# A change to a kernel

A Trainium2 kernel in raw Bass. Each change is traced through the code before it is run; then its result is given, and at the end why.

## The inputs

The reference program's inputs, by name, type and shape:

~~~text
x: float32 [2048, 512]
adj: float32 [2048, 2048]
L1_gnn_W: float32 [8, 512, 64]
L1_gnn_a1: float32 [8, 64]
L1_gnn_a2: float32 [8, 64]
L1_gnn_W1: float32 [256, 512]
L1_gnn_b1: float32 [256]
L1_gnn_W2: float32 [128, 256]
L1_gnn_b2: float32 [128]
L1_gnn_W3: float32 [256, 128]
L1_gnn_b3: float32 [256]
L1_gnn_W4: float32 [512, 256]
L1_gnn_b4: float32 [512]
~~~

## The kernel

This version passes the check below. Parts that the changes do not touch are left out, as marked.

~~~python
from contextlib import ExitStack, nullcontext
import concourse.bass as bass
from concourse import mybir
F32 = mybir.dt.float32
F32R = mybir.dt.float32r
U8 = mybir.dt.uint8
ALU = mybir.AluOpType
ACT = mybir.ActivationFunctionType
AX_X = mybir.AxisListType.X
P = 128
N = 2048
F = 512
T = N // P
H = 8
HD = F // H
HE = HD + 1
# ... lines 17 to 19 left out
SLOTS = 4
# ... lines 21 to 41 left out
def skewed(eng, count, stages, pause=None):
# ... lines 43 to 79 left out
def smooth_features(nc, bank, G, rows, rows_loaded, x, adj, adj_t):
    with ExitStack() as ctx:
        def sb(name, shape, dt=F32):
            return ctx.enter_context(nc.sbuf_tensor(name, shape, dt))
        def sem(name):
            return ctx.enter_context(nc.semaphore(name))
# ... lines 86 to 116 left out
        summed = sem("l0_summed")
# ... lines 118 to 131 left out
        with nc.Block() as block:
# ... lines 133 to 154 left out
            def _(v):
# ... lines 156 to 202 left out
                def invert(i, b):
# ... lines 204 to 221 left out
                    def product():
                        v.wait_ge(inv_chain, c + 4)
                        v.wait_ge(h_ready, i + 1)
                        v.tensor_scalar(hdinv[:, i, :], dinv[:, i, :], 0.5, None, ALU.mult).then_inc(inv_chain, 1)
                        x_parts(i, b, i)
                    return first, square, correct, last, product
                def step(turn, slot, before):
                    half_a, half_b, degree, guard = add_rows(turn, slot)
                    if before:
                        first, square, correct, last, product = invert(SLOTS * turn + slot - 1, (slot + 1) % 2)
                    half_a()
                    if before:
                        first()
                    half_b()
                    if before:
                        square()
                    degree()
                    if before:
                        correct()
                    guard()
                    if before:
                        last()
                        product()
# ... lines 245 to 319 left out
            def _(pe):
                pe.sem_inc(slot_free, 2)
                def products(s, b, g, first, last):
                    pe.wait_ge(lo_ready, s + 1)
                    pe.wait_ge(x_ready, s + 1)
                    for k in range(G8):
                        if first and g == 1:
                            pe.wait_ge(g_done, k + 1)
                        cols = slice(k * P, (k + 1) * P)
                        mm = split_product(pe, bank[k][:], s_hi[:, b, cols], s_lo[:, b, cols],
# ... lines 330 to 343 left out
def spread_and_project(nc, bank, G, rows, rows_loaded, x1, mask, wh, e, ident, x, adj_t, w, a1, a2, e_rows,
                       dst_top, x1_store):
    with ExitStack() as ctx:
        def sb(name, shape, dt=F32):
            return ctx.enter_context(nc.sbuf_tensor(name, shape, dt))
        def sem(name):
            return ctx.enter_context(nc.semaphore(name))
# ... lines 351 to 406 left out
        with nc.Block() as block:
            @block.sync
            def _(sp):
# ... lines 410 to 413 left out
                for n, a in enumerate((a1, a2)):
                    row = a.rearrange("h d -> (h d)").rearrange("(o f) -> o f", o=1)
                    sp.dma_start(a_b[:, n, :], row.to_broadcast([P, F])).then_inc(w_loaded, 16)
# ... lines 417 to 429 left out
            def _(a):
                def cut_hi(g, turns):
                    with a.Fori(*turns) as j:
                        for r in range(SLOTS):
                            a.wait_ge(rows_loaded[r], 16 * (T // SLOTS * (1 + g) + j) + 16)
                            a.wait_ge(slot_free, T * g + SLOTS * j + r + 1)
                            a.activation(a_hi[:, r % 2, :], rows[:, r, :], ACT.Copy).then_inc(hi_ready, 1)
                def roots(g):
                    half = slice(G8 * g, G8 * (g + 1))
                    a.wait_ge(var_ready, g + 1)
                    a.activation(root[:, half], var[:, half], ACT.Sqrt).then_inc(ln_root, 1)
# ... lines 441 to 444 left out
                def cut_turned(t, b):
                    a.wait_ge(turned, t + 3)
                    a.wait_ge(wh_summed, t + 1)
                    a.activation(g_hi[:, b, :], bank[b][:], ACT.Copy).then_inc(t_hi_ready, 1)
                def normalise(t, b):
                    a.wait_ge(turned, t + 1)
                    a.activation(h2[:, b, :], x1[:, t, :], ACT.Relu, bias=nmr[:, bass.ds(t, 1)],
                                 scale=rstd[:, bass.ds(t, 1)]).then_inc(h_ready, 1)
                def take_wh(t, b):
                    a.wait_ge(wh_summed, t + 3)
                    a.activation(wh[:, t, :, 0:HD], per_head(bank[2 + b][:]), ACT.Copy).then_inc(wh_ready, 1)
                a.sem_inc(wh_ready, 2)
# ... lines 457 to 464 left out
            def _(p):
                p.sem_inc(prod_ready, 1)
                def products(t, b):
                    p.wait_ge(wh_ready, t + 3)
                    p.wait_ge(e_ready, 2 * t + 2)
                    for n in range(2):
                        p.tensor_tensor(per_head(prod[:, b, n, :]), wh[:, t, :, 0:HD], per_head(a_b[:, n, :]),
                                        ALU.mult).then_inc(prod_ready, 1)
                skewed(p, T, ((products, 0),))
            @block.vector
            def _(v):
                v.memset(wh[:, :, :, HD:HE], 1.0)
                def cut(g, j, r):
# ... lines 478 to 481 left out
                    v.tensor_tensor(g_lo[:, b, :], G[:, i, :], g_hi[:, b, :].bitcast(F32),
                                    ALU.subtract).then_inc(g_ready, 1)
                    v.wait_ge(hi_ready, s + 1)
                    v.tensor_tensor(a_lo[:, b, :], rows[:, r, :], a_hi[:, b, :].bitcast(F32),
                                    ALU.subtract).then_inc(lo_ready, 1)
                    v.tensor_scalar(mask[:, i, g * GW:(g + 1) * GW], rows[:, r, :], 0.0, None,
                                    ALU.is_gt).then_inc(mask_done, 1)
                def add_y(g):
                    for k in range(G8):
                        n = G8 * g + k
                        v.wait_ge(acc_done, n + 1)
                        v.tensor_tensor(x1[:, n, :], bank[k][:], x1[:, n, :], ALU.add).then_inc(x1_done, 1)
# ... lines 494 to 496 left out
                def variances(g):
                    half = slice(G8 * g, G8 * (g + 1))
# ... lines 499 to 502 left out
                    v.tensor_scalar(var[:, half], mv[:, half, 1], EPS, None, ALU.add).then_inc(var_ready, 1)
                def norms(g):
                    half = slice(G8 * g, G8 * (g + 1))
                    v.wait_ge(ln_root, g + 1)
                    refine_rsqrt(v, ln_chain, 5 * g, var[:, half], root[:, half], rstd[:, half], tmp[:, half])
                    v.scalar_tensor_tensor(out=nmr[:, half], in0=mv[:, half, 0], scalar=-1.0,
                                           in1=rstd[:, half], op0=ALU.mult, op1=ALU.mult
# ... lines 510 to 525 left out
                for r in range(SLOTS):
                    cut(1, 2, r)
                    if r == 0:
                        v.wait_ge(w_chain, 1)
                        v.tensor_tensor(w_lo[:], w_rows, w_hi[:].bitcast(F32), ALU.subtract).then_inc(w_ready, 1)
# ... lines 531 to 534 left out
                def cut_turned(t, b):
                    v.wait_ge(t_hi_ready, t + 1)
                    v.tensor_tensor(g_lo[:, b, :], bank[b][:], g_hi[:, b, :].bitcast(F32),
                                    ALU.subtract).then_inc(t_lo_ready, 1)
                def reduce_e(t, b):
                    for n in range(2):
                        v.wait_ge(prod_ready, 2 * t + n + 2)
                        v.tensor_reduce(e[:, t, n * H:(n + 1) * H], per_head(prod[:, b, n, :]),
                                        AX_X, ALU.add).then_inc(e_ready, 1)
# ... lines 544 to 549 left out
                v.sem_inc(e_ready, 4)
# ... lines 551 to 563 left out
                v.tensor_copy(top_w[:], top[:].to_broadcast([2 * H, P])).then_inc(top_ready, 1)
# ... lines 565 to 567 left out
            def _(pe):
                pe.sem_inc(slot_free, 2)
                def products(s, b, g, first, last):
                    pe.wait_ge(g_ready, s + 1)
                    pe.wait_ge(lo_ready, s + 1)
                    for k in range(G8):
                        if first and g == 1:
                            pe.wait_ge(x1_done, k + 1)
                        cols = slice(k * P, (k + 1) * P)
                        mm = split_product(pe, bank[k][:], a_hi[:, b, cols], a_lo[:, b, cols],
                                           g_hi[:, b, :], g_lo[:, b, :], first)
                        if last:
                            mm.then_inc(acc_done, 1)
                    if not last:
                        mm.then_inc(slot_free, 1)
                for g in range(2):
# ... lines 584 to 588 left out
                    if g == 0:
                        pe.wait_ge(acc_done, G8)
                        pe.sem_inc(slot_free, 1)
                def turn(t, b):
                    pe.wait_ge(h_ready, t + 1)
                    for k in range(KC):
                        cols = slice(k * P, (k + 1) * P)
                        mm = pe.transpose(bank[b][:, cols], h2[:, b, cols], ident[:])
                    mm.then_inc(turned, 1)
                def project(t, b):
                    pe.wait_ge(t_lo_ready, t + 1)
                    pe.wait_ge(wh_ready, t + 1)
                    for k in range(KC):
                        cols = slice(k * P, (k + 1) * P)
                        mm = split_product(pe, bank[2 + b][:], g_hi[:, b, cols], g_lo[:, b, cols],
                                           w_hi[:, k, :], w_lo[:, k, :], k == 0)
                    mm.then_inc(wh_summed, 1)
                pe.wait_ge(x1_done, G8 + 4)
                pe.wait_ge(w_ready, 1)
                pe.sem_inc(turned, 2)
                pe.sem_inc(wh_summed, 2)
                skewed(pe, T, ((turn, 0), (project, 1)))
                for t in range(T):
                    if t % 4 == 0:
                        pe.wait_ge(e_ready, 2 * t + 8 + 4)
                    mm = pe.transpose(bank[4 + t // 4][0:2 * H, (t % 4) * P:(t % 4 + 1) * P], e[:, t, :], ident[:])
                    if t % 4 == 3:
                        mm.then_inc(e_turned, 1)
                pe.wait_ge(top_ready, 6)
                pe.matmul(bank[0][:, 0:2 * H], top_w[:], ident[0:2 * H, 0:2 * H], start=True, stop=True
                          ).then_inc(top_spread, 1)
def attend(nc, bank, wh, e, mask, e_rows, dst_top, wh_store):
    with ExitStack() as ctx:
        def sb(name, shape, dt=F32):
            return ctx.enter_context(nc.sbuf_tensor(name, shape, dt))
        def sem(name):
            return ctx.enter_context(nc.semaphore(name))
# ... lines 626 to 651 stand in the diff
        second_whole_ready = sem("l4_second_whole_ready")
        second_hi = sem("l4_second_hi")
        second_lo = sem("l4_second_lo")
        whole_ready = sem("l4_whole_ready")
        part_hi = sem("l4_part_hi")
        part_lo = sem("l4_part_lo")
        q_ready = sem("l4_q_ready")
        q_done = sem("l4_q_done")
        m_ready = sem("l4_m_ready")
# ... lines 661 to 713 stand in the diff
                v.tensor_tensor(args[1][:], s_n, top_t, ALU.add).then_inc(chain, 1)
                v.tensor_scalar(neg_d[:], d_m, -1.0, None, ALU.mult).then_inc(chain, 1)
                v.wait_ge(chain, 2)
                v.tensor_scalar(args[2][:], args[1][:], 1.0 - SLOPE, 0.0, ALU.mult, ALU.min).then_inc(args_ready, 1)
                v.wait_ge(args_ready, 2)
# ... lines 719 to 763 stand in the diff
                a.wait_ge(args_ready, 2)
# ... lines 765 to 879 stand in the diff
                    for pair_slot in range(2):
# ... lines 881 to 895 stand in the diff
    with ExitStack() as ctx:
        def sb(name, shape, dt=F32):
            return ctx.enter_context(nc.sbuf_tensor(name, shape, dt))
        def sem(name):
            return ctx.enter_context(nc.semaphore(name))
        rows = sb("l6_rows", [P, N])
        shut = sb("l6_shut", [P, N])
        dst = sb("l6_dst", [P, N])
        z = sb("l6_z", [P, N])
        probs = sb("l6_probs", [P, N])
        probs_t = sb("l6_probs_t", [P, T, P])
        top = sb("l6_top", [P, 1])
        sums = sb("l6_sums", [P, T, H, HE])
        wh_loaded = sem("l6_wh_loaded")
        rows_loaded = sem("l6_rows_loaded")
        dst_loaded = sem("l6_dst_loaded")
        masked = sem("l6_masked")
        scored = sem("l6_scored")
        exp_done = sem("l6_exp_done")
        turned = sem("l6_turned")
        copied = sem("l6_copied")
        summed = sem("l6_summed")
        kept = sem("l6_kept")
        def units(eng, body):
            with eng.Fori(0, T) as t:
                for h in range(H):
                    body(t, H * t + h, h)
        with nc.Block() as block:
            @block.sync
            def _(sp):
                with if_set(sp, retry):
                    sp.dma_start(wh[:].rearrange("p t h e -> p t (h e)"),
                                 wh_store.rearrange("(t p) f -> p t f", p=P)).then_inc(wh_loaded, 16)
                    def load(t, unit, h):
                        sp.wait_ge(kept, unit + 1)
                        if h == 0:
                            sp.dma_start(rows[:], adj[bass.ds(t * P, P), :]).then_inc(rows_loaded, 16)
                        sp.dma_start(dst[:], e_rows[H + h:H + h + 1, :].to_broadcast([P, N])).then_inc(dst_loaded, 16)
                    units(sp, load)
            @block.vector
            def _(v):
                with if_set(v, retry):
                    v.sem_inc(kept, 1)
                    def score(t, unit, h):
                        if h == 0:
# ... lines 941 to 943 left out
                            v.tensor_scalar(shut[:], rows[:], -NEG, NEG, ALU.mult, ALU.add).then_inc(masked, 1)
                            v.wait_ge(masked, 2 * t + 2)
                        v.wait_ge(dst_loaded, 16 * unit + 16)
                        v.tensor_scalar(z[:], dst[:], e[:, bass.ds(t, 1), h], None, ALU.add).then_inc(scored, 1)
                        v.wait_ge(scored, 6 * unit + 1)
                        v.scalar_tensor_tensor(out=z[:], in0=z[:], scalar=SLOPE, in1=z[:], op0=ALU.mult,
                                               op1=ALU.max).then_inc(scored, 1)
                        v.wait_ge(scored, 6 * unit + 2)
                        v.tensor_tensor(z[:], z[:], rows[:], ALU.mult).then_inc(scored, 1)
                        v.wait_ge(scored, 6 * unit + 3)
                        v.tensor_tensor(z[:], z[:], shut[:], ALU.add).then_inc(scored, 1)
# ... lines 955 to 957 left out
                        v.tensor_scalar(z[:], z[:], top[:], None, ALU.subtract).then_inc(scored, 1)
# ... lines 959 to 962 left out
                        v.wait_ge(summed, unit + 1)
                        v.tensor_copy(sums[:, bass.ds(t, 1), h, :].rearrange("p o e -> p (o e)"),
                                      bank[4][:, 0:HE]).then_inc(kept, 1)
                    units(v, score)
                    v.wait_ge(kept, T * H + 1)
                    v.tensor_copy(wh[:], sums[:]).then_inc(masked, 1)
# ... lines 969 to 976 left out
            def _(pe):
                with if_set(pe, retry):
                    pe.wait_ge(wh_loaded, 16)
                    def average(t, unit, h):
                        pe.wait_ge(exp_done, unit + 1)
                        for k in range(4):
                            for b in range(4):
                                m = 4 * k + b
                                mm = pe.transpose(bank[k][:, b * P:(b + 1) * P], probs[:, m * P:(m + 1) * P], ident[:])
                            mm.then_inc(turned, 1)
                        pe.wait_ge(copied, 4 * unit + 4)
                        for m in range(T):
                            mm = pe.matmul(bank[4][:, 0:HE], probs_t[:, m, :], wh[:, m, h, :], start=m == 0,
                                           stop=m == T - 1)
                        mm.then_inc(summed, 1)
                    units(pe, average)
def feed_forward(nc, bank, wh, ident, retry, again, x1_store, w1_t, b1, w2_t, b2, w3_t, b3, w4_t, b4, out):
    tag = "l7" if again else "l5"
    only_if = retry if again else None
    F1, F2, F3 = w1_t.shape[1], w2_t.shape[1], w3_t.shape[1]
    K1, K3 = F1 // P, F3 // P
    TC = 4
    CW = TC * P
    with ExitStack() as ctx:
        def sb(name, shape, dt=F32):
            return ctx.enter_context(nc.sbuf_tensor(name, shape, dt))
        def sem(name):
            return ctx.enter_context(nc.semaphore(name))
# ... lines 1005 to 1026 left out
        ROW_BANKS = (7, 4)
# ... lines 1028 to 1049 left out
        zs = wh[:].rearrange("p t h e -> p (t h) e")
        NCH = T // TC
        with nc.Block() as block:
            @block.sync
            def _(sp):
                with if_set(sp, only_if):
                    for dst, src in ((w1_s, w1_t.rearrange("(k p) f -> p k f", p=P)),
# ... lines 1057 to 1059 left out
                        sp.dma_start(dst[:], src).then_inc(w_loaded, 16)
                    sp.dma_start(b4_s[:, 0, :], b4.rearrange("(o f) -> o f", o=1).to_broadcast([P, F])
                                 ).then_inc(w_loaded, 16)
                    def rows(c):
                        return bass.ds(c * CW, CW)
# ... lines 1065 to 1069 left out
                    def store(c, b):
                        step = 1 if c == NCH - 1 else TC
                        for t in range(0, TC, step):
                            sp.wait_ge(out_ready, TC * c + t + step + 2)
                            done = sp.dma_start(out[(c * TC + t) * P:(c * TC + t + step) * P, :].rearrange(
                                "(t p) f -> p t f", p=P), res[:, b, t:t + step, :])
                            done.then_inc(last_stored[t] if step == 1 else stored[b], 16)
# ... lines 1077 to 1086 left out
            def _(v):
                with if_set(v, only_if):
                    enc_z = enc[:].rearrange("p t (h d) -> p (t h) d", h=H)
                    v.tensor_scalar(share[:], zs[:, :, HD:HE], TINY, None, ALU.max).then_inc(share_ready, 1)
# ... lines 1091 to 1093 left out
                    def elu(c):
                        halves = [slice((2 * c + k) * TC * H // 2, (2 * c + k + 1) * TC * H // 2) for k in range(2)]
                        here = [slice(k * TC * H // 2, (k + 1) * TC * H // 2) for k in range(2)]
                        for k in range(2):
                            z = zs[:, halves[k], 0:HD]
                            v.tensor_tensor(z, z, share[:, halves[k], :].to_broadcast([P, TC * H // 2, HD]),
                                            ALU.mult).then_inc(averaged, 1)
# ... lines 1101 to 1106 left out
                        for k in range(2):
                            v.tensor_scalar(enc_z[:, here[k], :], zs[:, halves[k], 0:HD], 0.0, -1.0, ALU.max,
                                            ALU.add).then_inc(pos_ready, 1)
                        for k in range(2):
                            v.wait_ge(exp_ready, 2 * c + k + 1)
                            v.wait_ge(pos_ready, 2 * c + k + 1)
                            v.tensor_tensor(enc_z[:, here[k], :], enc_z[:, here[k], :], neg[:, here[k], :],
                                            ALU.add).then_inc(enc_ready, 1)
                    def take_turned(c, ks):
                        for k in ks:
                            v.wait_ge(enc_t_hi_ready, KC * c + k + 1)
                            v.tensor_tensor(enc_t_lo[:, c % 2, k, :], bank[k % 2][:],
                                            enc_t_hi[:, c % 2, k, :].bitcast(F32), ALU.subtract
                                            ).then_inc(enc_t_ready, 1)
                    def finish(c):
                        b = c % 2
                        for t in range(TC):
                            v.wait_ge(rows_done, TC * c + t + 1)
                            v.tensor_tensor(res[:, b, t, :], bank[ROW_BANKS[t % 2]][:], res[:, b, t, :], ALU.add
                                            ).then_inc(out_ready, 1)
# ... lines 1127 to 1151 left out
            def _(a):
                with if_set(a, only_if):
                    def exp(c):
                        for k in range(2):
                            half = neg[:, k * TC * H // 2:(k + 1) * TC * H // 2, :]
# ... lines 1157 to 1170 left out
                    for c in range(NCH):
                        more = c + 1 < NCH
# ... lines 1173 to 1195 left out
            def _(pe):
                with if_set(pe, only_if):
                    def turn(c, ks):
                        pe.wait_ge(enc_ready, 2 * c + 2)
                        for k in ks:
                            if KC * c + k >= 2:
                                pe.wait_ge(enc_t_ready, KC * c + k - 1)
                            for t in range(TC):
                                mm = pe.transpose(bank[k % 2][:, t * P:(t + 1) * P], enc[:, t, k * P:(k + 1) * P],
# ... lines 1205 to 1213 left out
                    for c in range(NCH):
                        more = c + 1 < NCH
                        pe.wait_ge(enc_t_ready, KC * c + KC)
                        for m in range(K1):
                            for k in range(KC):
                                rows_of = slice(m * P, (m + 1) * P)
                                mm = split_product(pe, bank[2 + m][:], w1_hi[:, k, rows_of], w1_lo[:, k, rows_of],
# ... lines 1221 to 1223 left out
                        for k in range(K1):
                            pe.wait_ge(act_ready, 5 * c + k + 1)
                            mm = pe.matmul(bank[4][:], w2_s[:, k, :], o1[:, k, :], start=k == 0, stop=k == K1 - 1)
# ... lines 1227 to 1238 left out
                        for t in range(TC):
                            pe.wait_ge(out_ready, TC * c + t + 1)
                            for k in range(K3):
                                mm = pe.matmul(bank[ROW_BANKS[t % 2]][:], o3[:, k, t * P:(t + 1) * P], w4_s[:, k, :],
                                               start=k == 0, stop=k == K3 - 1)
                            mm.then_inc(rows_done, 1)
def build(nc, x, adj, adj_t, w, a1, a2, w1_t, b1, w2_t, b2, w3_t, b3, w4_t, b4, out):
# ... lines 1246 to 1248 left out
    with ExitStack() as ctx:
        def sb(name, shape, dt=F32, within=ctx):
            return within.enter_context(nc.sbuf_tensor(name, shape, dt))
        bank = [ctx.enter_context(nc.psum_tensor(f"bank{k}", [P, 512], F32)) for k in range(8)]
# ... lines 1253 to 1261 left out
        mask = sb("mask", [P, T, N], U8)
        wh = sb("wh", [P, T, H, HE])
# ... lines 1264 to 1291 left out
~~~

## The check

Each version is built for the chip and then run in the instruction-level simulator with its race detector on. The run must end, and the outputs must be finite and agree with the reference within bounds. A version can fail by a data race, a semaphore race, a deadlock, NaN or inf, wrong values, a read of memory that it has not written, or a refusal by the build. The simulator fills memory that was never written with NaN and refuses most reads of bytes that still belong to an earlier tile.

## Change 1, to the kernel above

~~~diff
--- before.py
+++ after.py
@@ -626,26 +626,32 @@
         GT = 4
         QW = GT * P
         QUAD = 4
-        NQ = T // QUAD
+        MR = 2 * QUAD
         PW = 4 * HE
         A_HI, C_HI, C_LO, A_LO = (slice(k * HE, (k + 1) * HE) for k in range(4))
         BOTH_C = slice(HE, 3 * HE)
+        Q_BANKS = ((0, 1, 2, 3), (2, 3, 4, 5))
+        M_BANKS = (4, 5, 0, 1)
+        S_BANKS = (6, 7)
         fac = {f: sb(f"fac_{f}", [P, T, H]) for f in "ABCD"}
         neg_d = sb("l4_neg_d", [P, T, H])
         args = [sb(f"l4_args{k}", [P, T, H]) for k in range(3)]
-        src = sb("l4_src", [P, 2, 2, QW])
-        q = sb("l4_q", [P, 2 * QUAD, QW], F32R)
-        m_r = sb("l4_mask", [P, 2 * QUAD, QW], F32R)
+        src = sb("l4_src", [P, 2, QW])
+        q = sb("l4_q", [P, T, QW], F32R)
+        m_r = sb("l4_mask", [P, MR, QW], F32R)
         parts = sb("l4_parts", [P, 2, 2, T, PW], F32R)
         whole = sb("l4_whole", [P, T, HE])
-        o = sb("l4_o", [P, 2, 3, GT, PW])
-        first_whole = o[:].rearrange("p a b c d -> p (a b c d)")[:, 0:4 * T * HE].rearrange(
-            "p (k t e) -> p k t e", k=4, t=T)
+        o_q = [sb(f"l4_o_q{hh}", [P, GT, PW]) for hh in range(2)]
+        o_m = sb("l4_o_m", [P, GT, PW])
+        def as_whole(tile):
+            return tile[:].rearrange("p g w -> p (g w)").rearrange("p (t e) -> p t e", t=T)
+        first_whole = [as_whole(tile) for tile in (o_q[0], o_q[1], o_m)] + [whole[:]]
         wh_stored = sem("l4_wh_stored")
         chain = sem("l4_chain")
         args_ready = sem("l4_args_ready")
         fac_ready = sem("l4_fac_ready")
         src_loaded = [sem(f"l4_src_loaded{b}") for b in range(2)]
+        src_filled = sem("l4_src_filled")
         first_whole_ready = sem("l4_first_whole_ready")
         first_hi = sem("l4_first_hi")
         first_lo = sem("l4_first_lo")
@@ -661,53 +667,64 @@
         m_done = sem("l4_m_done")
         q_bank_free = sem("l4_q_bank_free")
         m_bank_free = sem("l4_m_bank_free")
-        scaled = sem("l4_scaled")
-        o_free = sem("l4_o_free")
+        summed = sem("l4_summed")
         held = sem("l4_held")
-        SRC_EARLY = 2 * 2 * T
-        AHEAD = 2 * GT
         LAST = 4 * (H // 2) - 1
-        STEPS = 6
+        HALF = 7
+        STEPS = 13
         def rounds(eng, hp, body):
             with eng.Fori(0, 2) as k:
                 for b in range(2):
                     body(4 * hp + 2 * k + b, k, b)
-        def combine(eng, r, tiles, b, hp):
-            two = slice(2 * hp, 2 * hp + 2)
-            over_q = o[:, b, 0:2, :, :].rearrange("p h t e -> p t h e")
-            over_m = o[:, b, 2, :, :].rearrange("p t (h e) -> p t h e", h=2)
-            a_sum, c_sum, m_sum = over_q[:, :, :, A_HI], over_q[:, :, :, C_HI], over_m[:, :, :, 0:HE]
-            def step(n, out, in0, in1, op):
-                if n:
-                    eng.wait_ge(scaled, STEPS * r + n)
-                    eng.sem_inc(held, 1)
-                eng.tensor_tensor(out, in0, in1, op).then_inc(scaled, 1)
-            def factor(f):
-                return fac[f][:, tiles, two].unsqueeze(3).to_broadcast([P, GT, 2, HE])
-            eng.wait_ge(q_bank_free, GT * (2 * r + 3))
-            step(0, a_sum, a_sum, over_q[:, :, :, A_LO], ALU.add)
-            step(1, a_sum, a_sum, factor("B"), ALU.mult)
-            step(2, c_sum, c_sum, over_q[:, :, :, C_LO], ALU.add)
-            eng.wait_ge(m_bank_free, GT * (r + 2))
-            step(3, m_sum, m_sum, over_m[:, :, :, HE:2 * HE], ALU.add)
-            step(4, m_sum, m_sum, c_sum, ALU.subtract)
-            step(5, m_sum, m_sum, factor("D"), ALU.mult)
-            eng.wait_ge(scaled, STEPS * r + 6)
-            eng.sem_inc(held, 1)
-            eng.tensor_tensor(wh[:, tiles, two, :], a_sum, m_sum, ALU.add).then_inc(o_free, 1)
+        def combine(eng, r, tiles, hp):
+            over_m = o_m[:].rearrange("p t (h e) -> p t h e", h=2)
+            m_hi, m_lo = over_m[:, :, :, 0:HE], over_m[:, :, :, HE:2 * HE]
+            def follow(n):
+                eng.wait_ge(summed, STEPS * (r + 1) + n)
+                eng.sem_inc(held, 1)
+            def factor(f, hh):
+                h = 2 * hp + hh
+                return fac[f][:, tiles, h:h + 1].to_broadcast([P, GT, HE])
+            def chosen(hh, n):
+                of = o_q[hh]
+                eng.wait_ge(q_bank_free, GT * (2 * r + hh + 2))
+                eng.tensor_tensor(of[:, :, C_HI], of[:, :, C_HI], of[:, :, C_LO], ALU.add).then_inc(summed, 1)
+                eng.tensor_tensor(of[:, :, A_HI], of[:, :, A_HI], of[:, :, A_LO], ALU.add).then_inc(summed, 1)
+                follow(n + 2)
+                eng.tensor_tensor(of[:, :, A_HI], of[:, :, A_HI], factor("B", hh), ALU.mult).then_inc(summed, 1)
+            def finish(hh, n):
+                of = o_q[hh]
+                eng.tensor_tensor(m_hi[:, :, hh, :], m_hi[:, :, hh, :], of[:, :, C_HI],
+                                  ALU.subtract).then_inc(summed, 1)
+                follow(n + 1)
+                eng.tensor_tensor(m_hi[:, :, hh, :], m_hi[:, :, hh, :], factor("D", hh),
+                                  ALU.mult).then_inc(summed, 1)
+                follow(n + 2)
+                eng.tensor_tensor(wh[:, tiles, 2 * hp + hh, :], of[:, :, A_HI], m_hi[:, :, hh, :],
+                                  ALU.add).then_inc(summed, 1)
+            def first_head():
+                chosen(0, 0)
+                eng.wait_ge(m_bank_free, GT * (r + 2))
+                eng.tensor_tensor(m_hi, m_hi, m_lo, ALU.add).then_inc(summed, 1)
+                follow(HALF - 3)
+                finish(0, HALF - 3)
+            def second_head():
+                chosen(1, HALF)
+                follow(STEPS - 3)
+                finish(1, STEPS - 3)
+            return first_head, second_head
         with nc.Block() as block:
             @block.sync
             def _(sp):
                 for hp in range(H // 2):
                     def load(r, k, b, hp=hp):
-                        sp.wait_ge(q_ready, 2 * T * r + 2 * T)
                         for hh in range(2):
+                            sp.wait_ge(src_filled, 2 * r + hh + 1)
                             row = e_rows[2 * hp + hh:2 * hp + hh + 1, bass.ds(2 * QW * k + QW * b, QW)]
-                            sp.dma_start(src[:, b, hh, :], row.to_broadcast([P, QW])).then_inc(src_loaded[b], 16)
+                            sp.dma_start(src[:, hh, :], row.to_broadcast([P, QW])).then_inc(src_loaded[hh], 16)
                     rounds(sp, hp, load)
             @block.vector
             def _(v):
-                v.sem_inc(q_ready, SRC_EARLY)
                 s_n, d_m = e[:, :, 0:H], e[:, :, H:2 * H]
                 top_t = dst_top[:].to_broadcast([P, T, H])
                 v.tensor_tensor(args[0][:], d_m, top_t, ALU.subtract).then_inc(args_ready, 1)
@@ -719,45 +736,62 @@
                 v.tensor_scalar(args[1][:], args[1][:], SLOPE - 1.0, 0.0, ALU.mult, ALU.min).then_inc(args_ready, 1)
                 for n in range(2):
                     v.wait_ge(fac_ready, n + 1)
-                    v.tensor_tensor(first_whole[:, n, :, :], wh[:, :, 0, :],
+                    v.tensor_tensor(first_whole[n], wh[:, :, 0, :],
                                     fac["AC"[n]][:, :, 0:1].to_broadcast([P, T, HE]),
                                     ALU.mult).then_inc(first_whole_ready, 1)
                 for n in range(2):
                     v.wait_ge(first_hi, n + 1)
-                    v.tensor_tensor(parts[:, 0, 0, :, (A_LO, C_LO)[n]], first_whole[:, n, :, :],
+                    v.tensor_tensor(parts[:, 0, 0, :, (A_LO, C_LO)[n]], first_whole[n],
                                     parts[:, 0, 0, :, (A_HI, C_HI)[n]].bitcast(F32),
                                     ALU.subtract).then_inc(first_lo, 1)
                 for hp in range(H // 2):
                     def choose(r, k, b, hp=hp):
                         cols = bass.ds(2 * QW * k + QW * b, QW)
                         for hh in range(2):
-                            h = 2 * hp + hh
+                            h, u = 2 * hp + hh, 2 * r + hh
                             for i in range(T):
-                                if (i // QUAD + 2) % NQ != NQ - 1:
-                                    v.wait_ge(q_done, QUAD * (2 * NQ * r + NQ * hh) + i + 1)
-                                elif i % QUAD == 0:
-                                    v.wait_ge(q_done, QUAD * (2 * NQ * r + NQ * hh) + i + QUAD)
-                                if i == 0 and hh == 0:
-                                    v.wait_ge(src_loaded[b], 32 * (2 * hp + k) + 32)
-                                v.scalar_tensor_tensor(out=q[:, i % (2 * QUAD), :], in0=src[:, b, hh, :],
+                                if i < T - QUAD:
+                                    v.wait_ge(q_done, T * u + i + 1)
+                                elif i == T - QUAD:
+                                    v.wait_ge(q_done, T * u + T)
+                                if i == 0:
+                                    v.wait_ge(src_filled, u + 3)
+                                v.scalar_tensor_tensor(out=q[:, i, :], in0=bank[S_BANKS[hh]][:],
                                                        scalar=neg_d[:, i, h:h + 1], in1=mask[:, i, cols],
                                                        op0=ALU.is_ge, op1=ALU.mult).then_inc(q_ready, 1)
                     rounds(v, hp, choose)
-                v.wait_ge(o_free, 2 + LAST)
-                combine(v, LAST, slice(T - GT, T), LAST % 2, H // 2 - 1)
+                for head in combine(v, LAST, slice(T - GT, T), H // 2 - 1):
+                    head()
             @block.scalar
             def _(a):
                 a.sem_inc(q_bank_free, GT)
                 a.sem_inc(m_bank_free, GT)
+                a.sem_inc(src_filled, 2)
+                def fill_src(r, hh, again=True):
+                    if again:
+                        a.wait_ge(q_ready, T * (2 * (r - 1) + hh + 1))
+                    a.wait_ge(src_loaded[hh], 16 * r + 16)
+                    a.activation(bank[S_BANKS[hh]][:], src[:, hh, :], ACT.Copy).then_inc(src_filled, 1)
                 def take_mask(r, quad, cols):
-                    a.wait_ge(m_done, GT * (NQ * r + quad + 1))
-                    for i in range(QUAD):
-                        a.activation(m_r[:, quad % 2 * QUAD + i, :], mask[:, QUAD * quad + i, cols],
-                                     ACT.Copy).then_inc(m_ready, 1)
-                def take_q_sums(r, b, hh):
+                    for i in range(QUAD * quad, QUAD * quad + QUAD):
+                        if i >= MR:
+                            a.wait_ge(m_done, T * r + T + i - MR + 1)
+                        elif i < T - QUAD - MR:
+                            a.wait_ge(m_done, T * r + i + MR + 1)
+                        elif i == T - QUAD - MR:
+                            a.wait_ge(m_done, T * r + T)
+                        a.activation(m_r[:, i % MR, :], mask[:, i, cols], ACT.Copy).then_inc(m_ready, 1)
+                def take_q_sums(r, hh):
+                    a.wait_ge(summed, STEPS * r + (HALF, STEPS)[hh])
                     for t in range(GT):
-                        a.wait_ge(q_done, AHEAD + GT * (2 * NQ * r + NQ * hh + NQ - 1) + t + 1)
-                        a.activation(o[:, b, hh, t, :], bank[t][:, 0:PW], ACT.Copy).then_inc(q_bank_free, 1)
+                        a.wait_ge(q_done, T * (2 * r + hh) + 2 * T - GT + t + 1)
+                        a.activation(o_q[hh][:, t, :], bank[Q_BANKS[hh][t]][:, 0:PW], ACT.Copy
+                                     ).then_inc(q_bank_free, 1)
+                def take_m_sums(r):
+                    a.wait_ge(summed, STEPS * r + STEPS)
+                    for t in range(GT):
+                        a.wait_ge(m_done, T * r + 2 * T - GT + t + 1)
+                        a.activation(o_m[:, t, :], bank[M_BANKS[t]][:, 0:PW], ACT.Copy).then_inc(m_bank_free, 1)
                 a.wait_ge(args_ready, 1)
                 a.activation(fac["A"][:], args[0][:], ACT.Exp).then_inc(fac_ready, 1)
                 a.activation(fac["C"][:], args[0][:], ACT.Exp, scale=SLOPE).then_inc(fac_ready, 1)
@@ -765,115 +799,136 @@
                 a.activation(fac["B"][:], args[2][:], ACT.Exp).then_inc(fac_ready, 1)
                 a.wait_ge(args_ready, 3)
                 a.activation(fac["D"][:], args[1][:], ACT.Exp).then_inc(fac_ready, 1)
+                for hh in range(2):
+                    fill_src(0, hh, False)
                 for n in range(2):
                     a.wait_ge(first_whole_ready, n + 1)
-                    a.activation(parts[:, 0, 0, :, (A_HI, C_HI)[n]], first_whole[:, n, :, :],
+                    a.activation(parts[:, 0, 0, :, (A_HI, C_HI)[n]], first_whole[n],
                                  ACT.Copy).then_inc(first_hi, 1)
-                take_mask(0, 0, slice(0, QW))
                 for n in range(2):
                     a.wait_ge(second_whole_ready, n + 1)
-                    a.activation(parts[:, 0, 1, :, (C_HI, A_HI)[n]], first_whole[:, 2 + n, :, :],
+                    a.activation(parts[:, 0, 1, :, (C_HI, A_HI)[n]], first_whole[2 + n],
                                  ACT.Copy).then_inc(second_hi, 1)
+                take_mask(0, 0, slice(0, QW))
                 take_mask(0, 1, slice(0, QW))
                 for hp in range(H // 2):
                     def serve(r, k, b, hp=hp):
+                        more = hp + 1 < H // 2
                         cols = bass.ds(2 * QW * k + QW * b, QW)
                         after = bass.ds(2 * QW * k + QW, QW) if b == 0 else bass.ds(2 * QW - 2 * QW * k, QW)
+                        take_q_sums(r, 0)
+                        if more or r < LAST:
+                            fill_src(r + 1, 0)
                         take_mask(r, 2, cols)
-                        a.wait_ge(o_free, r + 1)
-                        take_q_sums(r, b, 0)
                         take_mask(r, 3, cols)
-                        if hp + 1 < H // 2:
+                        if more:
                             a.wait_ge(whole_ready, r + 1)
                             a.sem_inc(held, 1)
                             a.activation(parts[:, (hp + 1) % 2, k, :, (A_HI, C_HI)[b]], whole[:], ACT.Copy
                                          ).then_inc(part_hi, 1)
-                        take_mask(r + 1, 0, after)
-                        take_q_sums(r, b, 1)
-                        for t in range(GT):
-                            a.wait_ge(m_done, AHEAD + GT * (NQ * r + NQ - 1) + t + 1)
-                            a.activation(o[:, b, 2, t, :], bank[GT + t][:, 0:PW], ACT.Copy).then_inc(m_bank_free, 1)
-                        take_mask(r + 1, 1, after)
-                    rounds(a, hp, serve)
+                        take_m_sums(r)
+                        if more or r < LAST:
+                            take_mask(r + 1, 0, after)
+                            take_mask(r + 1, 1, after)
+                        take_q_sums(r, 1)
+                        if more or r < LAST:
+                            fill_src(r + 1, 1)
+                    if hp + 1 < H // 2:
+                        rounds(a, hp, serve)
+                    else:
+                        for n in range(4):
+                            serve(4 * hp + n, n // 2, n % 2)
             @block.gpsimd
             def _(p):
-                p.sem_inc(o_free, 2)
+                p.sem_inc(summed, STEPS)
                 p.sem_inc(part_lo, 1)
                 for n in range(2):
                     p.wait_ge(fac_ready, 2)
-                    p.tensor_tensor(first_whole[:, 2 + n, :, :], wh[:, :, 1, :],
+                    p.tensor_tensor(first_whole[2 + n], wh[:, :, 1, :],
                                     fac["CA"[n]][:, :, 1:2].to_broadcast([P, T, HE]),
                                     ALU.mult).then_inc(second_whole_ready, 1)
                 for n in range(2):
                     p.wait_ge(second_hi, n + 1)
-                    p.tensor_tensor(parts[:, 0, 1, :, (C_LO, A_LO)[n]], first_whole[:, 2 + n, :, :],
+                    p.tensor_tensor(parts[:, 0, 1, :, (C_LO, A_LO)[n]], first_whole[2 + n],
                                     parts[:, 0, 1, :, (C_HI, A_HI)[n]].bitcast(F32),
                                     ALU.subtract).then_inc(second_lo, 1)
                 for b in range(2):
-                    p.wait_ge(src_loaded[b], 32)
+                    p.wait_ge(src_loaded[b], 16)
                 p.dma_start(wh_store.rearrange("(t p) f -> p t f", p=P),
                             wh[:].rearrange("p t h e -> p t (h e)")).then_inc(wh_stored, 16)
                 p.wait_ge(fac_ready, 4)
+                p.wait_ge(second_lo, 2)
                 for hp in range(H // 2):
                     def cut_and_combine(r, k, b, hp=hp):
-                        if hp + 1 < H // 2:
+                        more = hp + 1 < H // 2
+                        first_head, second_head = combine(p, r, bass.ds(2 * GT * k + GT * b, GT), hp)
+                        if more:
                             head = bass.ds(2 * hp + 2 + k, 1)
                             p.wait_ge(part_lo, r + 1)
                             p.sem_inc(held, 1)
                             p.tensor_tensor(whole[:], wh[:, :, head, :].rearrange("p t o e -> p t (o e)"),
                                             fac["AC"[b]][:, :, head].to_broadcast([P, T, HE]),
                                             ALU.mult).then_inc(whole_ready, 1)
+                        if hp == 0:
+                            p.wait_ge(wh_stored, 16)
+                        first_head()
+                        if more:
                             p.wait_ge(part_hi, r + 1)
                             p.sem_inc(held, 1)
                             part = parts[:, (hp + 1) % 2, k, :, :]
                             p.tensor_tensor(part[:, :, (A_LO, C_LO)[b]], whole[:],
                                             part[:, :, (A_HI, C_HI)[b]].bitcast(F32),
                                             ALU.subtract).then_inc(part_lo, 1)
-                        if hp == 0:
-                            p.wait_ge(wh_stored, 16)
-                        if hp + 1 < H // 2:
-                            combine(p, r, bass.ds(2 * GT * k + GT * b, GT), b, hp)
-                        elif r < LAST:
-                            combine(p, r, slice(2 * GT * k + GT * b, 2 * GT * k + GT * (b + 1)), b, hp)
+                        second_head()
                     if hp + 1 < H // 2:
                         rounds(p, hp, cut_and_combine)
                     else:
-                        for n in range(4):
+                        for n in range(3):
                             cut_and_combine(4 * hp + n, n // 2, n % 2)
             @block.tensor
             def _(pe):
-                pe.sem_inc(q_done, AHEAD)
-                pe.sem_inc(m_done, AHEAD)
-                def q_quad(r, pair_slot, hh, quad):
-                    made = SRC_EARLY + 2 * T * r + T * hh + QUAD * quad
+                pe.sem_inc(q_done, T)
+                pe.sem_inc(m_done, T)
+                def wait_for_bank(r, phase, t):
+                    if phase == 0:
+                        pe.wait_ge((m_bank_free, q_bank_free)[t // 2], (GT * r + 3 + t, 2 * GT * r + t - 1)[t // 2])
+                    elif phase == 1:
+                        pe.wait_ge(q_bank_free, 2 * GT * r + 3 + t)
+                    else:
+                        pe.wait_ge((q_bank_free, m_bank_free)[t // 2], (2 * GT * r + 7 + t, GT * r + 3 + t)[t // 2])
+                def q_phase(r, pair_slot, hh):
+                    made = T * (2 * r + hh)
                     def product(t, i):
-                        return pe.matmul(bank[t][:, 0:PW], q[:, i % (2 * QUAD), t * P:(t + 1) * P],
-                                         parts[:, pair_slot, hh, i, :], start=i == 0, stop=i == T - 1,
-                                         skip_group_check=True)
-                    if quad < NQ - 1:
-                        for i in range(QUAD * quad, QUAD * (quad + 1)):
-                            pe.wait_ge(q_ready, made + i % QUAD + 1)
-                            for t in range(GT):
-                                if i == 0:
-                                    pe.wait_ge(q_bank_free, GT * (2 * r + hh) + t + 1)
-                                mm = product(t, i)
-                            mm.then_inc(q_done, 1)
-                    else:
-                        pe.wait_ge(q_ready, made + QUAD)
+                        return pe.matmul(bank[Q_BANKS[hh][t]][:, 0:PW], q[:, i, t * P:(t + 1) * P],
+                                         parts[:, pair_slot, hh, i, :], start=i == 0, stop=i == T - 1)
+                    for i in range(T - QUAD):
+                        pe.wait_ge(q_ready, made + i + 1)
                         for t in range(GT):
-                            for i in range(QUAD * quad, T):
-                                mm = product(t, i)
-                            mm.then_inc(q_done, 1)
-                def m_quad(r, pair_slot, quad):
-                    pe.wait_ge(m_ready, GT * (NQ * r + quad) + GT)
+                            if i == 0:
+                                wait_for_bank(r, 2 * hh, t)
+                            mm = product(t, i)
+                        mm.then_inc(q_done, 1)
+                    pe.wait_ge(q_ready, made + T)
                     for t in range(GT):
-                        if quad == 0:
-                            pe.wait_ge(m_bank_free, GT * r + t + 1)
-                        for b in range(QUAD):
-                            i = QUAD * quad + b
-                            mm = pe.matmul(bank[GT + t][:, 0:PW], m_r[:, i % (2 * QUAD), t * P:(t + 1) * P],
-                                           parts[:, pair_slot, :, i, BOTH_C], start=i == 0, stop=i == T - 1,
-                                           skip_group_check=True)
+                        for i in range(T - QUAD, T):
+                            mm = product(t, i)
+                        mm.then_inc(q_done, 1)
+                def m_phase(r, pair_slot):
+                    made = T * r
+                    def product(t, i):
+                        return pe.matmul(bank[M_BANKS[t]][:, 0:PW], m_r[:, i % MR, t * P:(t + 1) * P],
+                                         parts[:, pair_slot, :, i, BOTH_C], start=i == 0, stop=i == T - 1)
+                    for i in range(T - QUAD):
+                        pe.wait_ge(m_ready, made + i + 1)
+                        for t in range(GT):
+                            if i == 0:
+                                wait_for_bank(r, 1, t)
+                            mm = product(t, i)
+                        mm.then_inc(m_done, 1)
+                    pe.wait_ge(m_ready, made + T)
+                    for t in range(GT):
+                        for i in range(T - QUAD, T):
+                            mm = product(t, i)
                         mm.then_inc(m_done, 1)
                 pe.wait_ge(first_lo, 2)
                 with pe.Fori(0, H // 4) as j:
@@ -881,15 +936,10 @@
                         hp = 2 * j + pair_slot
                         def sum_up(r, k, b):
                             pe.wait_ge(part_lo, 4 * hp + 1)
-                            for hh in range(2):
-                                if hh:
-                                    pe.wait_ge(second_lo, 2)
-                                for half in range(2):
-                                    q_quad(r, pair_slot, hh, 2 * half)
-                                    q_quad(r, pair_slot, hh, 2 * half + 1)
-                                    if hh == 0 and half == 0:
-                                        pe.wait_ge(second_lo, 1)
-                                    m_quad(r, pair_slot, 2 * hh + half)
+                            q_phase(r, pair_slot, 0)
+                            pe.wait_ge(second_lo, 2)
+                            m_phase(r, pair_slot)
+                            q_phase(r, pair_slot, 1)
                         rounds(pe, hp, sum_up)
 def attend_exactly(nc, bank, wh, e, ident, retry, adj, e_rows, wh_store):
     NEG = -9e15
~~~

### Trace

1. The diff, hunk by hunk.
 - Tiles: `src` halves, `q` grows to 16 slots, and `m_r` keeps 8 (`MR`). `o` splits into `o_q[0]`, `o_q[1]`, `o_m`, and `first_whole` becomes views of those plus `whole`.
 - Banks: tables `Q_BANKS`, `M_BANKS`, `S_BANKS`.
 - Semaphores: `src_filled` and `summed` come in; `scaled` and `o_free` go.
 - `combine`: two heads, 13 counted steps. `load`: one DMA per `hh`.
 - Vector: `choose` reads a PSUM bank; `v.wait_ge(o_free, 2 + LAST)` goes.
 - Scalar: `fill_src`, `take_mask`, `take_q_sums`, `take_m_sums`, new order in `serve`.
 - GpSimd: initial increment of `summed`, `src_loaded` threshold 16, new order, last group `range(3)`.
 - PE: `q_phase`, `m_phase`, `wait_for_bank`; `skip_group_check` goes.

2. Space, bytes per partition: `src` 8192 to 4096, `q` 16384 to 32768, `o` 24960 to three tiles of 4160, which is 12480. The net change is -192, so nothing grows. `as_whole` maps 4*260 = 1040 onto 16*65 = 1040. Two semaphores leave and two arrive.

3. Do the rotating banks close? PE order per r is Q0 on 0,1,2,3, M on 4,5,0,1, Q1 on 2,3,4,5. Both free semaphores start at 4.
 - Q0 t=0 (bank 0) follows M t=2 of r-1, whose count is 4+4(r-1)+3 = 4r+3, the value waited. Q0 t=2 follows Q1 t=0 of r-1: 8r+1, and the formula `2 * GT * r + t - 1` gives it.
 - M t=0 (bank 4) follows Q1 t=2 of r-1: 8r+3, matching. M t=2 (bank 0) follows Q0 t=0 of r: 4+8r+1 = 8r+5, matching.
 - Q1 t=0 (bank 2) follows Q0 t=2: 8r+7. Q1 t=2 (bank 4) follows M t=0: 4r+5. Both match.
 At r=0 the carried-over thresholds are at most 4 and pass. Each bank has one open group, so a `start` clears no other group's bits; the Trainium skill's PSUM page makes clearing a per-bank matter. That also covers the removed `skip_group_check`.

4. Slots of `q`: `q_done` starts at 16. For u=2r+hh, slot i<12 was last read at u-1, count 16+16(u-1)+i+1 = 16u+i+1, the value waited. At i=12 the wait is 16u+16, covering 12 to 15. `q_ready` now starts at 0, and PE waits 16u+i+1, then 16u+16. Both agree.

5. Slots of `m_r`: i=8 at r=0 waits 17, the completion of i=0. i=0 at r=1 waits 16+9 = 25, the completion of i=8 at r=0 (16+9). i=4 waits 16r+16, all of r-1, covering 5 to 7. Closed.

6. `src` path: fill (r,hh) brings `src_filled` to 2+2r+hh+1. `load` waits 2r+hh+1, the fill of r-1, so one DMA per semaphore is in flight. `fill_src` waits `src_loaded[hh]` at 16r+16 and `q_ready` at 16(2(r-1)+hh+1), the last read of that bank. `choose` waits u+3 = 2r+hh+3, its own fill. Scalar writes bank 6 only when Vector has finished it, and likewise 7, so no bank collision. The operand mix is one PSUM tensor and one SBUF tensor; the PSUM page allows one PSUM input. GpSimd never names a bank.

7. Aliases: does `take_q_sums(0, 0)` overwrite `first_whole[0]` too soon? It waits for `q_done` 29, and PE began after `pe.wait_ge(first_lo, 2)`, so the reads are over. `o_m` is overwritten after `m_done`, behind `pe.wait_ge(second_lo, 2)`. `whole` as `first_whole[3]` is overwritten after the added `p.wait_ge(second_lo, 2)`. Closed.

8. Deadlock at r=0: `take_q_sums(0,0)` needs `summed` 7 (13 present) and `q_done` 29. M then gets banks 0,1 from `q_bank_free` 5,6. `take_mask(0,2)` needs m i=0..3, already fed. `whole_ready` 1 comes before `first_head` on GpSimd, so Scalar passes on to `take_m_sums`. Q1 gets banks 4,5 at `m_bank_free` 5,6. A middle round r has the same shape, with `summed` waits satisfied by combine r-1, whose inputs Scalar supplied earlier. At r=15 the `more or r < LAST` guards stop fills and masks. No cycle.

9. Counting `combine(r)`: it starts from 13(r+1).
 - `chosen(0,0)` makes 1 and 2, `follow(2)`, then 3. The mask add makes 4, `follow(4)`, then 5, 6, 7 = `HALF`.
 - `chosen(1,7)` makes 8, 9, 10, and `finish(1,10)` makes 11, 12, 13.
 Inside one engine each read after write has its `follow`. `take_q_sums(r,0)` waits 13r+7 and the other two wait 13r+13, which are the ends of the readers in combine r-1.

10. The handover between engines: GpSimd runs combine for r=12,13,14, and Vector runs r=15. Both increment `summed`. What orders Vector's first increment after GpSimd's last? The former guard `v.wait_ge(o_free, 2 + LAST)` is gone. Vector's first action is `eng.wait_ge(q_bank_free, GT * (2 * r + hh + 2))`, which is 4*32 = 128, and then two increments of `summed`.

11. Following 128 back: it is the last copy of `take_q_sums(15,0)`. That waited `summed` 13*15+7 = 202, only the first head of combine 14. GpSimd's second head of 14 produces 203 to 208, starting from `q_bank_free` 8*14+12 = 124, given just before. PE's Q0 of r=15 waits `m_bank_free` 63, 64 and `q_bank_free` 121, 122, none of which depends on that second head. The choose of u=31 waits `q_done` and `src_filled` only; fill (15,1) waits `q_ready` and `src_loaded`. No path orders 203..208 before Vector's increments.

12. Consequence: with `summed` at 202, Vector can add 2. GpSimd's `follow(9)` for r=14 waits 13*15+9 = 204 and is then met before its own additions finish. Likewise Scalar's `take_m_sums(15)` waits 208, which 3 GpSimd increments may be missing from once Vector has added 3, and it may write `o_m` still read by combine 14. Data are thus at risk as well, but first through a wait that different increments can meet. Vector's own `follow(2)` waits 210, which needs both engines; that comes only after the mixing increments.

13. Could timing hide it? Q0 of r=15 is 64 matmuls and Vector has a whole choose to issue, so GpSimd probably finishes first in a simulated run and the numbers come out right. Nothing enforces it, and the race detector asks for order, not for luck.

14. Weighing: banks, slots, source fills, aliases and space all close. The one fault is the unguarded handover of `summed` from GpSimd to Vector at r=15. It exists on every schedule as a missing order, with the data race on `o_m` only its possible consequence. The forecast is a semaphore race reported on `summed`.

Verdict before the run: it fails with a semaphore race (chance of passing: 12 in 100).

### Result

The version failed with a semaphore race.

~~~text
SemaphoreRace: DVE (I-4093) increments semaphore 187:l4_summed from 208 to 209 and is not ordered after Pool (I-6374)'s wait for it >= 204, which can be met by Pool (I-6371) (incremented it to 203), Pool (I-6372) (incremented it to 204) and also by Pool (I-6371) (incremented it to 203) and this update: on hardware the wait may pass after either.
~~~

## Trying a fix

Steps 10 to 12 found this: Pool's wait >= 204 is the `follow(9)` of combine 14, and DVE I-4093, logged from 208 to 209, opens combine 15. The handover must be ordered; Vector has to wait for `summed` 208, 13 * 16, before its first increment.

~~~diff
--- before.py
+++ after.py
@@ -761,4 +761,5 @@
                                                        op0=ALU.is_ge, op1=ALU.mult).then_inc(q_ready, 1)
                     rounds(v, hp, choose)
+                v.wait_ge(summed, STEPS * (LAST + 1))
                 for head in combine(v, LAST, slice(T - GT, T), H // 2 - 1):
                     head()
~~~

The initial 13 and fifteen combines of 13 make exactly 208, all from GpSimd, so Vector's increments now follow every increment that waits up to 208 count, including Scalar's in group 15. GpSimd's combine 14 needs copies of group 14 only, and nothing from Vector beyond its issued chooses, so no cycle appears. The remaining risk is a separate fault in the new bank or slot rotation that the first report hid; the counts checked so far close. Chance of passing: 88 in 100.

The patched version passed the check.

The pass confirms that Vector's wait for 208 cures the reported race; the patched version was not run on a chip. The patch gives up only the chance that Vector starts the first head of combine 15 while GpSimd is still in the second head of combine 14. The change's banks, tiles and split by heads all stay. The printed code shows no other handover of `summed` between engines.

## Why change 1 failed

For a wait for at least a count, an increment that it did not count is safe when it is ordered after the wait, or after the increments that the wait counted. Vector's first two had neither order. This is how the tools judge such a wait, and the message shows a case that fails it. Before the change, `v.wait_ge(o_free, 2 + LAST)` held Vector until GpSimd's fifteen combines had ended.

The failing code lets a chip be harmed. With GpSimd at 206 and two from Vector, `take_m_sums(15)` can pass its wait and overwrite `o_m`, which the second head still reads. Whether the timing on a chip reaches this was not tried.

The trace in hindsight. The forecast before the first run was right. Steps 10 and 11 decided it, and step 12 named the wait that the check then reported.

Step 12 is false in "3 GpSimd increments may be missing from once Vector has added 3". Vector's third increment stands behind `follow(2)`, a wait for 210. Only two can be added early, so at most two are missing at 208. The multiply and the final add of `finish(1, ...)` are then still open, so the danger to `o_m` remains.

The result bears out step 13 for the simulated run: GpSimd had finished when Vector added its first, and the race was reported all the same. The patched version's pass fits the closings on space, banks, slots and aliases in steps 2 to 9.

To carry over. When two engines increment one semaphore in turn, check each wait on it against the increments that it does not count. For a wait for at least a count, each is safe when it is ordered after the wait, or after the increments that the wait counted. One way to get that order is to let the second engine wait for the first one's final count before its own first increment.
